# A change to a kernel

A Trainium2 kernel in raw Bass. Each change is traced through the code before it is run; then its result is given, and at the end why.

## The inputs

From the reference program:

~~~python
kernel_name = 'mk_seq_postln_d1_jaxref_r4_cf3726'
_drawn_inputs = setup_inputs
def setup_inputs(seed: int=0):
    np.random.seed(seed)
    _w = jnp.asarray
    def _L0_attn_setup():
        import jax, jax.numpy as jnp
        import numpy as np
        import math
        D_MODEL = 256
        N_HEADS = 16
        D_HEAD = D_MODEL // N_HEADS
        key = jax.random.key(seed)
        k1, k2, k3 = jax.random.split(key, 3)
        x = jax.random.normal(k1, (4, 512, D_MODEL), dtype=jnp.float32)
        s = 1.0 / math.sqrt(D_MODEL)
        W_qkv = jax.random.uniform(k2, (3 * D_MODEL, D_MODEL), jnp.float32, -s, s)
        W_proj = jax.random.uniform(k3, (D_MODEL, D_MODEL), jnp.float32, -s, s)
        return {'x': x, 'W_qkv': W_qkv, 'W_proj': W_proj}
    _L0_attn_in = _L0_attn_setup()
    def _L0_ffn_setup():
        import jax, jax.numpy as jnp
        import numpy as np
        DIM = 256
        HIDDEN = 768
        SCALE = 1.0 / 127.0
        def _dequant(w_int, dtype):
            return w_int.astype(dtype) * jnp.asarray(SCALE, dtype)
        key = jax.random.key(seed)
        k_x, k_g, k_u, k_d = jax.random.split(key, 4)
        x = jax.random.normal(k_x, (4, 512, DIM), dtype=jnp.float32)
        w_gate = jax.random.randint(k_g, (HIDDEN, DIM), -127, 128, dtype=jnp.int32)
        w_up = jax.random.randint(k_u, (HIDDEN, DIM), -127, 128, dtype=jnp.int32)
        w_down = jax.random.randint(k_d, (DIM, HIDDEN), -127, 128, dtype=jnp.int32)
        return {'x': x, 'w_gate': w_gate, 'w_up': w_up, 'w_down': w_down}
    _L0_ffn_in = _L0_ffn_setup()
    _d = {'L0_attn_x': _L0_attn_in['x'], 'L0_attn_W_qkv': _L0_attn_in['W_qkv'], 'L0_attn_W_proj': _L0_attn_in['W_proj'], 'L0_ffn_w_gate': _L0_ffn_in['w_gate'], 'L0_ffn_w_up': _L0_ffn_in['w_up'], 'L0_ffn_w_down': _L0_ffn_in['w_down']}
    _x0 = _d['L0_attn_x']
    _d['L0_attn_x'] = jax.random.normal(jax.random.fold_in(jax.random.key(seed), 1), (8, 1024, 256), dtype=_x0.dtype)
    del _x0
    return _d
def setup_inputs(seed=0):
    import zlib
    import numpy as np
    out = dict(_drawn_inputs(seed))
    spreads = {}
    factors = {}
    for name, (base, spread) in spreads.items():
        noise = np.random.default_rng([zlib.crc32(name.encode()), seed]).standard_normal(out[name].shape)
        drawn = base * np.exp(spread * noise) if base else spread * noise
        out[name] = jnp.asarray(drawn.astype(out[name].dtype))
    for name, factor in factors.items():
        out[name] = (out[name] * factor).astype(out[name].dtype)
    return out
~~~

## The kernel

This version passes the check below. Parts that the changes do not touch are left out, as marked.

~~~python
from contextlib import ExitStack
import concourse.bass as bass
from concourse import mybir
F32 = mybir.dt.float32
BF16 = mybir.dt.bfloat16
F16 = mybir.dt.float16
I32 = mybir.dt.int32
ALU = mybir.AluOpType
ACT = mybir.ActivationFunctionType
AX = mybir.AxisListType
RING = 3
def attention_order(groups, slots, diagonal, units):
# ... lines 13 to 24 left out
    rows, parts, ready, pv_end = {}, {}, {}, {}
# ... lines 26 to 96 left out
def block_kernel(nc, x, w_qkv, w_proj, w_gate, w_up, w_down, out):
    P = 128
    B, T, D = x.shape
    HID = w_gate.shape[0]
    H = 16
    DH = D // H
    NTOK = B * T
    CH = 512
    NCH = NTOK // CH
    TILES = CH // P
    KC = D // P
# ... lines 108 to 113 left out
    SOFT_SCALE = 1.0 / float(DH) ** 0.5
    W_SCALE = 1.0 / 127.0
    LOWEST = -3.0e38
    HI, LO = 0, 1
# ... lines 118 to 137 left out
    def unit_cols(unit):
        return min(QT // 2, unit[1] + 1 - QT // 2 * unit[2])
    def on_diagonal(unit):
        return unit[1] // (QT // 2) == unit[2]
# ... lines 142 to 146 left out
    qk_dram = nc.dram_tensor("qk_parts", [2, 2, D, NTOK], F16, kind="Internal").ap()
    v_dram = nc.dram_tensor("v_rows", [NTOK, D], F32, kind="Internal").ap()
    a_dram = nc.dram_tensor("attn_rows", [NTOK, D], F32, kind="Internal").ap()
    v_tiles = v_dram.rearrange("(c p) d -> p c d", p=P)
    a_tiles = a_dram.rearrange("(c p) d -> p c d", p=P)
    with ExitStack() as ctx:
        def sb(name, shape, dt):
            return ctx.enter_context(nc.sbuf_tensor(name, shape, dt))
        def sem(name):
            return ctx.enter_context(nc.semaphore(name))
        ps = ctx.enter_context(nc.psum_tensor("ps", [P, 8, 512], F32))
        ident = sb("ident", [P, P], F32)
        ident_bf = sb("ident_bf", [P, P], BF16)
# ... lines 160 to 185 stand in the diff
        wgate_b = sb("wgate_b", [P, HC, D], BF16)
        wup_b = sb("wup_b", [P, HC, D], BF16)
        wdown_b = sb("wdown_b", [P, KC, HID], BF16)
        x1 = [sb(f"x1_{i}", [P, TILES, D], F32) for i in range(2)]
        stats = sb("stats", [P, 2, TILES, 6], F32)
        mean_var = sb("mean_var", [P, 2, TILES, 2], F32)
        var_eps = sb("var_eps", [P, 2, TILES], F32)
        rstd = sb("rstd", [P, 2, TILES], F32)
        with ExitStack() as early:
            def sb_early(name, shape, dt):
                return early.enter_context(nc.sbuf_tensor(name, shape, dt))
            wqkv_n = sb_early("wqkv_n", [P, 3 * KC, D], F32)
            wgate_n = sb_early("wgate_n", [P, HC, D], I32)
            wup_n = sb_early("wup_n", [P, HC, D], I32)
            wdown_n = sb_early("wdown_n", [P, KC, HID], I32)
        with ExitStack() as middle:
            def sb_middle(name, shape, dt):
                return middle.enter_context(nc.sbuf_tensor(name, shape, dt))
            q_stack = [sb_middle(f"q_stack{i}", [P, HG // 2, T], F16) for i in range(4)]
            v_flat = [sb_middle(f"v_flat{i}", [P, QT, HG * DH], F32) for i in range(2)]
            k_stack = [sb_middle(f"k_stack{i}", [P, HG // 2, T], F16) for i in range(4)]
            unit_rows = sb_middle("unit_rows", [2, HG // 2, T], F16)
            v_ones = [sb_middle(f"v_ones{i}", [P, QT, HG, 32], F32) for i in range(2)]
            probs = [sb_middle(f"probs{i}", [P, HG, CH], F32) for i in range(RING)]
            row_max = sb_middle("row_max", [P, 2, 2, HG // 2, QT], F32)
            max_parts = sb_middle("max_parts", [P, 3, NM], F16)
            max_rows = sb_middle("max_rows", [3 * NM, P], F16)
            o_sb = sb_middle("o_sb", [P, CH], F32)
# ... lines 214 to 224 stand in the diff
        h_lo = sb("h_lo", [P, HC, CH], F16)
        z_sb = [sb(f"z_sb{i}", [P, TILES, D], F32) for i in range(2)]
        w_loaded = {n: sem(f"w_loaded_{n}") for n in ("qkv", "proj", "gate", "up", "down")}
        consts_ready = sem("consts_ready")
# ... lines 229 to 235 stand in the diff
        pool_passed = sem("pool_passed")
        sp_passed = sem("sp_passed")
        x_loaded = [sem(f"x_loaded{i}") for i in range(4)]
        w_max_done = sem("w_max_done")
        w_max_shared = sem("w_max_shared")
        w_scale_step = sem("w_scale_step")
        x_max_done = sem("x_max_done")
        x_max_shared = sem("x_max_shared")
        scale_step = sem("scale_step")
        scale_ready = sem("scale_ready")
        unit_rows_loaded = sem("unit_rows_loaded")
        xt_ready = sem("xt_ready")
        xt_copied = [sem("xt_copied_act"), sem("xt_copied_dve")]
        qk_ready = sem("qk_ready")
        part_hi_done = sem("part_hi_done")
        qk_bank_free = sem("qk_bank_free")
# ... lines 252 to 275 left out
        y_done = sem("y_done")
# ... lines 277 to 293 left out
        out_stored = [sem(f"out_stored{i}") for i in range(2)]
        def bank_bf(b):
            return ps[:, b, :].bitcast(BF16)
        def bank_flat16(b):
            return ps[:, b, :].bitcast(F16)
        def bank_f16(b):
            return ps[:, b, :].bitcast(F16).rearrange("p (k t) -> p k t", k=KC)
        units = []
# ... lines 302 to 308 stand in the diff
            for kc in range(KC):
                for r in (0, 3):
                    units.append((name, [src[:, r + i, kc * P:(kc + 1) * P] for i in range(3)],
                                  dst[:, kc, r * P:(r + 3) * P]))
# ... lines 313 to 318 stand in the diff
        def unit_bank(unit, b):
            name, tiles, dst = unit
            bank = bank_bf(b) if name in casts else ps[:, b, :]
            return bank[:, 0:len(tiles) * P]
        PAIRS_LOOPED = NCH // 2 - 1
        TURN_HI, TURN_LO = 1, 3
        PAIRS_C = NCH // 2 - 2
        def tile_cols(t):
            return slice(t * P, (t + 1) * P)
        order = attention_order(GROUPS, slots, diagonal,
                                [(unit_cols(u), on_diagonal(u), HG if u[0] is None else 2) for u in max_units])
        after = order.index(("oT", GROUPS - 2, 1)) + 1
        order.insert(after, ("aT",))
        for part in range(2):
            for _ in range(2):
                after = next(k for k in range(after + 1, len(order)) if order[k][0] == "pv")
            order.insert(after + 1, ("pj", part))
# ... lines 336 to 341 left out
        @block.sync
        def _(sp):
            sp.dma_start(wqkv_n[:], w_qkv.rearrange("(r p) d -> p r d", p=P)).then_inc(w_loaded["qkv"], 16)
            for c in range(4):
                sp.dma_start(x_sb[c][:], x_tiles[:, c * TILES:(c + 1) * TILES, :]).then_inc(x_loaded[c], 16)
            sp.dma_start(wproj_n[:], w_proj.rearrange("(r p) d -> p r d", p=P)).then_inc(w_loaded["proj"], 16)
            sp.dma_start(wgate_n[:], w_gate.rearrange("(r p) d -> p r d", p=P)).then_inc(w_loaded["gate"], 16)
            sp.dma_start(wup_n[:], w_up.rearrange("(r p) d -> p r d", p=P)).then_inc(w_loaded["up"], 16)
# ... lines 350 to 357 stand in the diff
                    sp.wait_ge(qk_bank_free, 4 * c + 4 + m + 1)
                    sp.dma_start(
                        qk_dram[m // 2, :, (m % 2) * P:(m % 2 + 1) * P, c * CH:(c + 1) * CH].rearrange("w r t -> r w t"),
                        parts[m][:]).then_inc(parts_stored[m], 16)
                sp.wait_ge(v_copied[0], c + 2)
                sp.wait_ge(v_copied[1], c + 2)
                sp.dma_start(v_tiles[:, c * TILES:(c + 1) * TILES, :], v_sb[c % 2][:]).then_inc(v_stored[c % 2], 16)
            for c in range(NCH - 2):
                chunk_a(c)
            def load_stacks(n, blocks=range(len(PAIRS))):
                b, g = divmod(n, NG)
                for r in blocks:
                    pair = PAIRS[r]
                    for which, stack in ((0, q_stack), (1, k_stack)):
                        src = qk_dram[which, pair[which], g * HG * DH:(g + 1) * HG * DH, b * T:(b + 1) * T]
                        by_side = src.rearrange("(p i r) t -> i r p t", p=HG // 2, i=2)
                        for i in range(2):
                            row = i * SIDE + r * DH
                            sp.dma_start(stack[g][row:row + DH, :, :], by_side[i]).then_inc(stack_loaded[g], 16)
            def load_v(n):
                b, g = divmod(n, NG)
                sp.dma_start(v_flat[n % 2][:], v_tiles[:, b * QT:(b + 1) * QT, g * HG * DH:(g + 1) * HG * DH]
                             ).then_inc(v_loaded[n % 2], 16)
            def load_max_rows(n):
                sp.wait_ge(exp_done, 3 + bank_use["mT", n] + 1)
# ... lines 383 to 388 left out
            def store_attn(n, half):
                b, g = divmod(n, NG)
                sp.wait_ge(s_free, 2 + pair_use["oT", n, half] + 1)
                sp.dma_start(a_tiles[:, b * QT + half * HQ:b * QT + (half + 1) * HQ, g * HG * DH:(g + 1) * HG * DH],
                             attn_sb[half][:].rearrange("p t j d -> p t (j d)")).then_inc(attn_stored[half], 16)
            for m in range(4):
                sp.wait_ge(parts_stored[m], 16 * (T // CH + 1))
            sp.wait_ge(w_cast, 3)
            sp.wait_ge(preset, 4)
            for g in range(4):
                for i in range(2):
                    row = i * SIDE + ROWS
                    sp.dma_start(k_stack[g][row:row + 2, :, :], unit_rows[:]).then_inc(unit_rows_loaded, 16)
# ... lines 402 to 404 left out
            for m in range(4):
                sp.wait_ge(parts_stored[m], 16 * (NCH + 1))
            for par in range(2):
                sp.wait_ge(v_stored[par], 16 * (NCH // 2 + 1))
# ... lines 409 to 413 left out
            def load_xa(c, par):
                sp.dma_start(x_sb[par][:], x_tiles[:, bass.ds(c * TILES, TILES), :]).then_inc(xa_loaded[par], 16)
                sp.dma_start(a_sb[par][:], a_tiles[:, bass.ds(c * TILES, TILES), :]).then_inc(xa_loaded[par], 16)
            for step in order:
                if step[0] == "mT":
                    load_max_rows(step[1])
                elif step[0] == "oT":
                    n, half = step[1:]
                    store_attn(n, half)
                    if (n, half) == (NG, 1):
                        for k in range(2):
                            sp.wait_ge(attn_stored[k], 16 * (NG + 1))
                        load_xa(0, 0)
                        load_xa(1, 1)
                elif step[0] == "pv" and step[2] == NS - 1 and step[1] + NG < GROUPS:
                    sp.wait_ge(pv_done, RING + NS * (step[1] + 1))
                    load_stacks(step[1] + NG)
                elif step[0] == "pv" and step[2] == 1 and step[1] + 2 < GROUPS:
                    sp.wait_ge(v_expanded, step[1] + 1)
                    load_v(step[1] + 2)
            for half in range(2):
                sp.wait_ge(attn_stored[half], 16 * (GROUPS + 1))
            def load_behind(c, par):
                sp.wait_ge(y_done, 2 * c + 2)
                load_xa(c + 2, par)
            def store_out(c, par):
                sp.wait_ge(out_ready, c + 1)
                sp.dma_start(out_tiles[:, bass.ds(c * TILES, TILES), :], z_sb[par][:]).then_inc(out_stored[par], 16)
# ... lines 442 to 450 left out
            for par in range(2):
                sp.wait_ge(out_stored[par], 16 * (NCH // 2 + 1))
        @block.gpsimd
        def _(pool):
            pool.memset(ident[:], 0.0).then_inc(consts_ready, 1)
            pool.wait_ge(consts_ready, 1)
            pool.affine_select(out=ident[:], in_=ident[:], compare_op=ALU.not_equal, fill=1.0, base=0,
                               pattern=[[-1, P]], channel_multiplier=1).then_inc(consts_ready, 1)
            pool.memset(above[:], 0.0).then_inc(consts_ready, 1)
            pool.memset(minus_half[:], -0.5)
            pool.memset(one_of_half[:], 0.0).then_inc(consts_ready, 1)
            pool.wait_ge(consts_ready, 4)
            pool.affine_select(out=above[:], in_=above[:], compare_op=ALU.is_ge, fill=LOWEST,
                               base=0, pattern=[[-1, P + SIDE]], channel_multiplier=1).then_inc(consts_ready, 1)
            pool.tensor_copy(ident_bf[:], ident[:]).then_inc(consts_ready, 1)
            pool.tensor_copy(ident_f16[:], ident[:]).then_inc(consts_ready, 1)
            for h in range(2):
                for i in range(2):
                    side = slice(i * SIDE, (i + 1) * SIDE)
                    pool.wait_ge(consts_ready, 7 + 2 * h + i)
                    pool.tensor_copy(one_of_half[side, h, h * SIDE:(h + 1) * SIDE],
                                     ident[side, side]).then_inc(consts_ready, 1)
            pool.wait_ge(consts_ready, 11)
            def share_x_max(b):
# ... lines 475 to 481 stand in the diff
            for k, (name, n_, b_) in enumerate((("gate", wgate_n, wgate_b), ("up", wup_n, wup_b),
                                                ("down", wdown_n, wdown_b))):
                pool.wait_ge(w_loaded[name], 16)
                pool.tensor_copy(b_[:], n_[:]).then_inc(w_cast, 1)
                pool.wait_ge(w_cast, k + 1)
            for b in range(2, B):
                share_x_max(b)
            for i in range(2):
# ... lines 490 to 521 left out
            def chunk_c(c, has_prev, has_next):
                for hc in range(HC):
# ... lines 524 to 526 left out
                    pool.tensor_tensor(h_lo[:, hc, :], h_sb[hc % 3][:], h_hi[:, hc, :],
                                       ALU.subtract).then_inc(h_lo_done, 1)
                if has_prev:
                    inverse_deviation(1, ln2_step, c - 1)
            chunk_c(0, False, True)
            for c in range(1, NCH - 1):
                chunk_c(c, True, True)
            chunk_c(NCH - 1, True, False)
# ... lines 535 to 566 stand in the diff
            act.sem_inc(o_copied, 1)
            def copy_max_rows(turned, bank):
                act.wait_ge(max_turned, turned)
                act.copy(max_rows[:], bank_flat16(bank)[0:3 * NM, 0:P]).then_inc(exp_done, 1)
            for u, unit in enumerate(late_units):
                act.wait_ge(late_wt_ready, u + 1)
                act.copy(unit[2], unit_bank(unit, 4 + u % 4)).then_inc(late_wt_copied, 1)
            scale_of_batch = act.alloc_register("scale_of_batch")
            act.wait_ge(scale_ready, B)
            def exponential(step):
# ... lines 577 to 582 left out
                act.activation(probs[(NS * n + s) % RING][:, j, 0:w], ps[:, 4 + use % 3, 0:w], ACT.Exp,
                               scale=scale_of_batch).then_inc(exp_done, 1)
            def copy_o(n, half):
                act.wait_ge(pv_done, RING + NS * n + HALF_END[half] + 1)
                act.wait_ge(recip_done, 2 * n + half + 1)
                act.copy(o_sb[:], ps[:, 7, :]).then_inc(o_copied, 1)
            def copy_at(c):
                act.wait_ge(at_ready, 2 * c + 1)
                act.wait_ge(proj_ready, 2 * c + 2)
                act.copy(a_t[:, 0, :], ps[:, 0, :]).then_inc(at_copied[0], 1)
# ... lines 593 to 605 left out
            def split_x1(c, par):
                act.wait_ge(x1_ready, c + 1)
                act.copy(x1_hi_rows[:], x1[par][:]).then_inc(x1_hi_split, 1)
            def x1_high(c):
                act.wait_ge(x1t_ready[0], c + 1)
                act.copy(x1_hi[:], bank_f16(0)).then_inc(x1_done[0], 1)
            def chunk_c(c, par, has_next):
                for hc in range(HC + 1):
                    if hc < HC:
                        act.wait_ge(gate_ready, HC * c + hc + 1)
                        act.wait_ge(h_done, HC * c + hc + 1)
                        act.activation(silu[hc % 2][:], ps[:, 4 + 2 * (hc % 2), :], ACT.Silu,
                                       scale=W_SCALE).then_inc(silu_done, 1)
                    if hc == HC - 1 and has_next:
                        split_x1(c + 1, 1 - par)
                    if hc >= 1:
# ... lines 622 to 624 left out
                        act.copy(h_hi[:, hc - 1, :], h_sb[(hc - 1) % 3][:]).then_inc(h_hi_done, 1)
# ... lines 626 to 628 left out
            for i in range(0, PAIRS_LOOPED):
                for par in range(2):
                    chunk_c(2 * i + par, par, True)
                    x1_high(2 * i + par + 1)
                    copy_at(2 * i + par + 2)
            chunk_c(NCH - 2, 0, True)
            x1_high(NCH - 1)
            chunk_c(NCH - 1, 1, False)
# ... lines 637 to 663 stand in the diff
                dve.tensor_scalar(bits(power), bits(bound), EXPONENT, None, ALU.bitwise_and).then_inc(step, 1)
                dve.tensor_scalar(bits(inverse), bits(bound), EXPONENT, EXPONENT, ALU.bitwise_and,
                                  ALU.bitwise_xor).then_inc(step, 1)
            def scales(b):
                dve.wait_ge(x_max_shared, b + 1)
# ... lines 669 to 710 stand in the diff
            dve.sem_inc(recip_done, 1)
            for half in range(2):
                dve.sem_inc(attn_stored[half], 16)
            dve.wait_ge(consts_ready, 6)
            def row_maxima(step):
                use = pair_use[step]
                p, qt, half = unit = max_units[step[2]]
                w = P * unit_cols(unit)
                banks = ps[:, 2 * (use % 2):2 * (use % 2) + 2, :]
                dve.wait_ge(s_ready, use + 1)
                if p is None:
                    dve.tensor_reduce(row_max[:, half, :, :, qt], banks.rearrange("r i (p k) -> r i p k", p=2)[:, :, :, 0:w],
                                      AX.X, ALU.max).then_inc(s_free, 1)
                else:
                    dve.tensor_reduce(row_max[:, half, :, p, qt], banks[:, :, 0:w], AX.X, ALU.max).then_inc(s_free, 1)
            def split_max(count):
# ... lines 727 to 735 left out
                dve.tensor_scalar(max_parts[:, HI, :], maxima, 1.0 / MAX_UNIT, None, ALU.mult).then_inc(max_step, 1)
                dve.wait_ge(max_step, 2 * count + 2)
                dve.scalar_tensor_tensor(out=max_parts[:, LO, :], in0=maxima, scalar=1.0 / MAX_UNIT,
                                         in1=max_parts[:, HI, :], op0=ALU.mult,
                                         op1=ALU.subtract).then_inc(max_parts_ready, 1)
                dve.wait_ge(max_parts_ready, count + 1)
            def normalise(step):
                use = pair_use[step]
                _, n, half = step
                turned = ps[:, 2 * (use % 2), :].rearrange("p (t j e) -> p t j e", t=HQ, j=HG)
# ... lines 746 to 749 left out
                dve.tensor_tensor(attn_sb[half][:], turned[:, :, :, 0:DH],
                                  recip[:, half].unsqueeze(3).to_broadcast([P, HQ, HG, DH]),
                                  ALU.mult).then_inc(s_free, 1)
            def copy_at(c):
                dve.wait_ge(at_ready, 2 * c + 2)
                dve.wait_ge(proj_ready, 2 * c + 2)
                dve.tensor_copy(a_t[:, 1, :], ps[:, 1, :]).then_inc(at_copied[1], 1)
            def y_bank(c, i, par, k):
# ... lines 758 to 766 stand in the diff
                if TILES - 1 in tiles:
                    last.then_inc(step, 1)
            def ln_variance(ln, step, c):
                dve.wait_ge(step, 3 * c + 1)
                dve.sem_inc(dve_passed, 1)
                for t in range(TILES):
                    last = dve.bn_aggr(mean_var[:, ln, t, :], stats[:, ln, t, :])
                last.then_inc(step, 1)
                dve.wait_ge(step, 3 * c + 2)
                dve.tensor_scalar(var_eps[:, ln, :], mean_var[:, ln, :, 1], EPS, None, ALU.add).then_inc(step, 1)
            def ln_apply(ln, c, buf, done):
                dve.wait_ge(rstd_done[ln], c + 1)
                for t in range(TILES):
                    last = dve.tensor_scalar(buf[:, t, :], buf[:, t, :], mean_var[:, ln, t, 0:1],
                                             rstd[:, ln, t:t + 1], ALU.subtract, ALU.mult)
                last.then_inc(done, 1)
            for step in order:
# ... lines 784 to 789 left out
                elif step[0] == "aT":
# ... lines 791 to 793 left out
                    dve.wait_ge(y_done, 2)
# ... lines 795 to 801 left out
            def z_banks(c, i, par):
                for k in range(2):
# ... lines 804 to 806 left out
                    dve.scalar_tensor_tensor(out=z_sb[par][:, 2 * k:2 * k + 2, :].rearrange("p t d -> p (t d)"),
                                             in0=ps[:, 2 + k, :], scalar=2.0 * W_SCALE,
                                             in1=x1[par][:, 2 * k:2 * k + 2, :].rearrange("p t d -> p (t d)"),
                                             op0=ALU.mult, op1=ALU.add).then_inc(z_done, 1)
            def split_x1(c, par):
                dve.wait_ge(x1_hi_split, c + 1)
                dve.tensor_tensor(x1_lo_rows[:], x1[par][:], x1_hi_rows[:], ALU.subtract).then_inc(x1_lo_split, 1)
            def x1_low(c):
                dve.wait_ge(x1t_ready[1], c + 1)
                dve.tensor_copy(x1_lo[:], bank_f16(1)).then_inc(x1_done[1], 1)
            def hidden(c, hc):
# ... lines 818 to 820 left out
                dve.scalar_tensor_tensor(out=h_sb[hc % 3][:], in0=ps[:, 5 + 2 * (hc % 2), :], scalar=0.5 * W_SCALE,
                                         in1=silu[hc % 2][:], op0=ALU.mult, op1=ALU.mult).then_inc(h_done, 1)
            def chunk_c(c, i, par, has_prev, has_next, has_third):
# ... lines 824 to 831 left out
                if has_next:
                    dve.wait_ge(y_done, 2 * n + 2)
# ... lines 834 to 860 left out
            for c in range(NCH - 3, NCH):
                chunk_c(c, c // 2, c % 2, True, c < NCH - 1, c < NCH - 2)
            z_banks(NCH - 1, PAIRS_LOOPED, 1)
            dve.wait_ge(z_done, 2 * NCH + 2)
            ln_stats(1, ln2_step, NCH - 1, z_sb[1], range(TILES))
            ln_variance(1, ln2_step, NCH - 1)
            ln_apply(1, NCH - 1, z_sb[1], out_ready)
        @block.tensor
        def _(pe):
            def turn_weights(unit, b, ready):
                name, tiles, dst = unit
                for n, tile in enumerate(tiles):
                    last = pe.transpose(unit_bank(unit, b)[:, tile_cols(n)], tile,
                                        ident_bf[:] if name in casts else ident[:])
                last.then_inc(ready, 1)
# ... lines 876 to 911 stand in the diff
                pe.wait_ge(xt_copied[k], NCH + 1)
                pe.wait_ge(v_copied[k], NCH + 1)
            pe.wait_ge(qk_bank_free, 4 * NCH + 4)
            pe.wait_ge(preset, 4)
            pe.wait_ge(consts_ready, 11)
            pe.wait_ge(unit_rows_loaded, 16 * 8)
            pe.sem_inc(pv_done, RING)
            pe.sem_inc(proj_ready, 2)
            def scores_for_max(step):
                use = pair_use[step]
                unit = max_units[step[2]]
                g, (p, qt, half), w = step[1] % NG, unit, P * unit_cols(unit)
# ... lines 924 to 926 left out
                sides = [slice(i * SIDE, (i + 1) * SIDE) for i in range(2)]
                for p, c0 in ((0, 0), (1, CH // 2)) if p is None else ((p, 0),):
                    for i in range(2):
                        rows = slice(i * SIDE, i * SIDE + ROWS)
                        last = pe.matmul(ps[:, 2 * (use % 2) + i, c0:c0 + w], q_stack[g][rows, p, tile_cols(qt)],
                                         k_stack[g][rows, p, half * CH:half * CH + w], start=True,
                                         stop=not on_diagonal(unit))
                    for h, cols in ((0, P), (1, SIDE)) if on_diagonal(unit) else ():
                        for i in range(2):
                            last = pe.matmul(ps[:, 2 * (use % 2) + i, c0 + w - cols:c0 + w], one_of_half[sides[i], h, :],
                                             above[sides[i], i * SIDE:i * SIDE + cols], start=False, stop=h == 1)
                last.then_inc(s_ready, 1)
            def turn_max(step):
# ... lines 940 to 942 left out
                pe.transpose(bank_flat16(bank)[0:3 * NM, 0:P], max_parts[:].rearrange("p a m -> p (a m)"),
                             ident_f16[:]).then_inc(max_turned, 1)
# ... lines 945 to 955 left out
            def values(n, s):
# ... lines 957 to 966 left out
                for j in range(HG):
                    last = pe.matmul(ps[32 * j:32 * j + 32, 7, c0:c0 + w * P], v_ones[n % 2][:, kt, j, :],
                                     probs[(NS * n + s) % RING][:, j, 0:w * P], start=kt == 0, stop=s == HALF_END[half])
                last.then_inc(pv_done, 1)
            def turn_o(step):
# ... lines 972 to 975 left out
                if n == GROUPS - 1:
                    pe.wait_ge(y_done, 2)
                for t in range(HQ):
                    last = pe.transpose(ps[:, 2 * (use % 2), tile_cols(t)], o_sb[:, tile_cols(t)], ident[:])
                last.then_inc(s_ready, 1)
            def turn_late_weights(u):
                name = late_units[u][0]
                pe.wait_ge(w_loaded[name], 16)
                if name in casts:
                    pe.wait_ge(w_cast, casts[name])
                    pe.wait_ge(consts_ready, 6)
# ... lines 987 to 989 left out
            def turn_attn(c, i, par, first=False):
# ... lines 991 to 994 left out
                for kc in range(KC):
                    for t in range(TILES):
                        last = pe.transpose(ps[:, kc, tile_cols(t)], a_sb[par][:, t, kc * P:(kc + 1) * P], ident[:])
                    last.then_inc(at_ready, 1)
            def project(c, tiles=range(TILES)):
                pe.wait_ge(at_copied[0], c + 1)
                pe.wait_ge(at_copied[1], c + 1)
                for t in tiles:
                    for kc in range(KC):
                        last = pe.matmul(ps[:, 2 + t // 2, (t % 2) * D:(t % 2 + 1) * D], a_t[:, kc, tile_cols(t)],
                                         wproj_t[:, kc, :], start=kc == 0, stop=kc == KC - 1)
                    if t % 2:
                        last.then_inc(proj_ready, 1)
# ... lines 1008 to 1031 left out
            def turn_x1(c, part):
                rows, split = ((x1_hi_rows, x1_hi_split), (x1_lo_rows, x1_lo_split))[part]
                pe.wait_ge(split, c + 1)
                for kc in range(KC):
                    for t in range(TILES):
                        last = pe.transpose(bank_f16(part)[:, kc, tile_cols(t)], rows[:, t, kc * P:(kc + 1) * P],
                                            ident_f16[:])
                last.then_inc(x1t_ready[part], 1)
            def chunk_c(c, i, par, has_next, has_third):
                for part in range(2):
                    pe.wait_ge(x1_done[part], c + 1)
                for hc in range(HC):
# ... lines 1044 to 1047 left out
                    for w, bank, ready in ((wgate_t, 4, gate_ready), (wup_t, 5, up_ready)):
                        for kc in range(KC):
                            for part in (x1_hi, x1_lo):
                                last = pe.matmul(ps[:, bank + 2 * (hc % 2), :], w[:, kc, hc * P:(hc + 1) * P], part[:, kc, :],
                                                 start=kc == 0 and part is x1_hi, stop=kc == KC - 1 and part is x1_lo)
                        last.then_inc(ready, 1)
                if has_next:
                    pe.wait_ge(y_done, 2 * c + 4)
                for hc in range(HC):
# ... lines 1057 to 1061 left out
                    for t in range(TILES):
                        for part in (h_hi, h_lo):
                            last = pe.matmul(ps[:, 2 + t // 2, (t % 2) * D:(t % 2 + 1) * D], part[:, hc, tile_cols(t)],
                                             wdown_t[:, hc, :], start=hc == 0 and part is h_hi and t % 2 == 0,
                                             stop=hc == HC - 1 and part is h_lo, skip_group_check=True)
                        if hc == HC - 1 and t % 2:
                            last.then_inc(down_ready, 1)
# ... lines 1069 to 1093 left out
~~~

## The check

Each version is built for the chip and then run in the instruction-level simulator with its race detector on. The run must end, and the outputs must be finite and agree with the reference within bounds. A version can fail by a data race, a semaphore race, a deadlock, NaN or inf, wrong values, a read of memory that it has not written, or a refusal by the build. The simulator fills memory that was never written with NaN and refuses most reads of bytes that still belong to an earlier tile.

## Change 1, to the kernel above

~~~diff
--- before.py
+++ after.py
@@ -160,26 +160,24 @@
         ident_f16 = sb("ident_f16", [P, P], F16)
         above = sb("above", [P, P + SIDE], BF16)
         one_of_half = sb("one_of_half", [P, 2, P], BF16)
-        w_max = sb("w_max", [P, 2], F32)
-        w_max_all = sb("w_max_all", [P, 2], F32)
-        w_power = sb("w_power", [P, 2], F32)
-        w_scale = sb("w_scale", [P, 2], F32)
-        w_power_qk = sb("w_power_qk", [P, 1], F32)
+        w_max = sb("w_max", [P, 1], F32)
+        w_max_all = sb("w_max_all", [P, 1], F32)
+        w_power = sb("w_power", [P, 1], F32)
+        w_scale = sb("w_scale", [P, 1], F32)
         x_max = sb("x_max", [P, NCH], F32)
         x_max_all = sb("x_max_all", [P, NCH], F32)
         x_bound = sb("x_bound", [P, B], F32)
         x_power = sb("x_power", [P, B], F32)
         x_scale = sb("x_scale", [P, B], F32)
-        qk_scale = sb("qk_scale", [P, B, 2], F32)
+        v_scale = sb("v_scale", [P, B], F32)
         exp_scale = sb("exp_scale", [P, B], F32)
         minus_half = sb("minus_half", [P, TILES], F32)
-        wqkv_t = sb("wqkv_t", [P, KC, 3 * D], F32)
+        wqkv_t = [sb(f"wqkv_t_{part}", [P, KC, 3 * D], F16) for part in ("hi", "lo")]
         wproj_t = sb("wproj_t", [P, KC, D], F32)
         wgate_t = sb("wgate_t", [P, KC, HID], BF16)
         wup_t = sb("wup_t", [P, KC, HID], BF16)
         wdown_t = sb("wdown_t", [P, HC, D], BF16)
         x_sb = [sb(f"x_sb{i}", [P, TILES, D], F32) for i in range(4)]
-        x_t = [sb(f"x_t{i}", [P, KC, CH], F32) for i in range(2)]
         parts = [sb(f"parts{i}", [P, 2, CH], F16) for i in range(4)]
         v_sb = [sb(f"v_sb{i}", [P, TILES, D], F32) for i in range(2)]
         wproj_n = sb("wproj_n", [P, KC, D], F32)
@@ -214,11 +212,13 @@
             recip = sb_middle("recip", [P, 2, HQ, HG], F32)
             attn_sb = [sb_middle(f"attn_sb{i}", [P, HQ, HG, DH], F32) for i in range(2)]
         a_sb = v_sb
-        a_t = x_t[0]
+        a_t = sb("a_t", [P, KC, CH], F32)
         x1_hi_rows = sb("x1_hi_rows", [P, TILES, D], F16)
         x1_lo_rows = sb("x1_lo_rows", [P, TILES, D], F16)
         x1_hi = sb("x1_hi", [P, KC, CH], F16)
         x1_lo = sb("x1_lo", [P, KC, CH], F16)
+        x_rows = [x1_hi_rows, x1_lo_rows]
+        x_t = [[x1_hi, x1_lo], [sb("x_t_hi", [P, KC, CH], F16), sb("x_t_lo", [P, KC, CH], F16)]]
         silu = [sb(f"silu{i}", [P, CH], F32) for i in range(2)]
         h_sb = [sb(f"h_sb{i}", [P, CH], F32) for i in range(3)]
         h_hi = sb("h_hi", [P, HC, CH], F16)
@@ -229,7 +229,10 @@
         preset = sem("preset")
         w_cast = sem("w_cast")
         wt_ready = sem("wt_ready")
-        wt_copied = [sem("wt_copied_act"), sem("wt_copied_dve")]
+        wt_hi_split = sem("wt_hi_split")
+        wt_lo_split = sem("wt_lo_split")
+        x_hi_split = sem("x_hi_split")
+        x_lo_split = sem("x_lo_split")
         late_wt_ready = sem("late_wt_ready")
         late_wt_copied = sem("late_wt_copied")
         dve_passed = sem("dve_passed")
@@ -302,7 +305,7 @@
         for kc in range(KC):
             for r in (0, 3):
                 units.append(("qkv", [wqkv_n[:, r + i, kc * P:(kc + 1) * P] for i in range(3)],
-                              wqkv_t[:, kc, r * P:(r + 3) * P]))
+                              slice(r * P, (r + 3) * P)))
         for kc in range(KC):
             units.append(("proj", [wproj_n[:, r, kc * P:(kc + 1) * P] for r in range(KC)], wproj_t[:, kc, :]))
         for name, src, dst in (("gate", wgate_b, wgate_t), ("up", wup_b, wup_t)):
@@ -313,6 +316,7 @@
         for hc in range(0, HC, 2):
             units.append(("down", [wdown_b[:, r, (hc + i) * P:(hc + i + 1) * P] for i in range(2) for r in range(KC)],
                           wdown_t[:, hc:hc + 2, :].rearrange("p a b -> p (a b)")))
+        EARLY_ORDER = (0, 2, 1, 3)
         casts = {"gate": 1, "up": 2, "down": 3}
         early_units = [u for u in units if u[0] == "qkv"]
         late_units = [u for u in units if u[0] != "qkv"]
@@ -350,8 +354,7 @@
             sp.dma_start(wdown_n[:], w_down.rearrange("(r p) d -> p r d", p=P)).then_inc(w_loaded["down"], 16)
             def chunk_a(c):
                 if c + 4 < NCH:
-                    sp.wait_ge(xt_ready, 2 * c + 2)
-                    sp.wait_ge(x_max_done, c + 1)
+                    sp.wait_ge(x_lo_split, c + 1)
                     sp.dma_start(x_sb[c % 4][:], x_tiles[:, (c + 4) * TILES:(c + 5) * TILES, :]
                                  ).then_inc(x_loaded[c % 4], 16)
                 for m in range(4):
@@ -475,7 +478,7 @@
                 pool.wait_ge(x_max_done, 2 * b + 2)
                 pool.partition_all_reduce(x_max_all[:, 2 * b:2 * b + 2], x_max[:, 2 * b:2 * b + 2], P,
                                           bass.bass_isa.ReduceOp.max).then_inc(x_max_shared, 1)
-            pool.wait_ge(w_max_done, 2)
+            pool.wait_ge(w_max_done, 1)
             pool.partition_all_reduce(w_max_all[:], w_max[:], P, bass.bass_isa.ReduceOp.max).then_inc(w_max_shared, 1)
             share_x_max(0)
             share_x_max(1)
@@ -535,32 +538,47 @@
             inverse_deviation(1, ln2_step, NCH - 1)
         @block.scalar
         def _(act):
-            for u in range(0, len(early_units), 2):
-                act.wait_ge(wt_ready, u + 1)
-                act.copy(early_units[u][2], unit_bank(early_units[u], u)).then_inc(wt_copied[0], 1)
             act.sem_inc(xt_copied[0], 1)
             act.sem_inc(v_copied[0], 1)
             for m in range(4):
                 act.sem_inc(parts_stored[m], 16)
-            def copy_xt(c):
+            def split_x_hi(c):
+                act.wait_ge(x_loaded[c % 4], 16 * (c // 4) + 16)
+                act.wait_ge(scale_ready, c // 2 + 1)
+                if c:
+                    act.wait_ge(xt_ready, 2 * c - 1)
+                act.activation(x_rows[HI][:], x_sb[c % 4][:], ACT.Copy,
+                               scale=x_scale[:, c // 2:c // 2 + 1]).then_inc(x_hi_split, 1)
+            def split_w_hi(u):
+                act.wait_ge(wt_ready, u + 1)
+                act.activation(wqkv_t[HI][:, u // 2, early_units[u][2]], unit_bank(early_units[u], 2 + u), ACT.Copy,
+                               scale=w_scale[:]).then_inc(wt_hi_split, 1)
+            def copy_xt_hi(c):
                 act.wait_ge(xt_ready, 2 * c + 1)
                 act.wait_ge(v_ready, 2 * c + 2)
-                act.copy(x_t[c % 2][:, 0, :], ps[:, 0, :]).then_inc(xt_copied[0], 1)
+                act.copy(x_t[c % 2][HI][:], bank_f16(0)).then_inc(xt_copied[0], 1)
             def part_hi(c, m):
                 act.wait_ge(qk_ready, 4 * c + m + 1)
                 act.wait_ge(parts_stored[m], 16 * c + 16)
-                act.activation(parts[m][:, HI, :], ps[:, 2 + m, :], ACT.Copy,
-                               scale=qk_scale[:, c // 2, m // 2:m // 2 + 1]).then_inc(part_hi_done, 1)
+                act.copy(parts[m][:, HI, :], ps[:, 2 + m, :]).then_inc(part_hi_done, 1)
             def chunk_a(c):
                 if c + 1 < NCH:
-                    copy_xt(c + 1)
-                act.wait_ge(scale_ready, c // 2 + 1)
-                for m in range(4):
-                    part_hi(c, m)
+                    split_x_hi(c + 1)
+                part_hi(c, 0)
+                part_hi(c, 1)
+                if c + 1 < NCH:
+                    copy_xt_hi(c + 1)
+                part_hi(c, 2)
+                part_hi(c, 3)
                 act.wait_ge(v_ready, 2 * c + 4 + 1)
                 act.wait_ge(v_stored[c % 2], 16 * (c // 2) + 16)
                 act.copy(v_sb[c % 2][:, 0:2, :].rearrange("p t d -> p (t d)"), ps[:, 6, :]).then_inc(v_copied[0], 1)
-            copy_xt(0)
+            split_x_hi(0)
+            for u in EARLY_ORDER[0:2]:
+                split_w_hi(u)
+            copy_xt_hi(0)
+            for u in EARLY_ORDER[2:4]:
+                split_w_hi(u)
             for c in range(NCH):
                 chunk_a(c)
             act.sem_inc(exp_done, 3)
@@ -637,27 +655,34 @@
         @block.vector
         def _(dve):
             dve.wait_ge(w_loaded["qkv"], 16)
-            for which in range(2):
-                dve.tensor_reduce(w_max[:, which:which + 1], wqkv_n[:, 2 * which:2 * which + 2, :], AX.XY, ALU.max,
-                                  apply_absolute_value=True).then_inc(w_max_done, 1)
+            dve.tensor_reduce(w_max[:], wqkv_n[:], AX.XY, ALU.max, apply_absolute_value=True).then_inc(w_max_done, 1)
             def x_maximum(c):
                 dve.wait_ge(x_loaded[c % 4], 16 * (c // 4) + 16)
                 dve.tensor_reduce(x_max[:, c:c + 1], x_sb[c % 4][:], AX.XY, ALU.max,
                                   apply_absolute_value=True).then_inc(x_max_done, 1)
             x_maximum(0)
             x_maximum(1)
-            for u in range(1, len(early_units), 2):
-                dve.wait_ge(wt_ready, u + 1)
-                dve.tensor_copy(early_units[u][2], unit_bank(early_units[u], u)).then_inc(wt_copied[1], 1)
             dve.sem_inc(xt_copied[1], 1)
             dve.sem_inc(qk_bank_free, 4)
             dve.sem_inc(v_copied[1], 1)
             for par in range(2):
                 dve.sem_inc(v_stored[par], 16)
-            def copy_xt(c):
+            def split_x_lo(c):
+                dve.wait_ge(x_hi_split, c + 1)
+                if c:
+                    dve.wait_ge(xt_ready, 2 * c)
+                dve.scalar_tensor_tensor(out=x_rows[LO][:], in0=x_sb[c % 4][:], scalar=x_scale[:, c // 2:c // 2 + 1],
+                                         in1=x_rows[HI][:], op0=ALU.mult, op1=ALU.subtract).then_inc(x_lo_split, 1)
+            def split_w_lo(n):
+                u = EARLY_ORDER[n]
+                dve.wait_ge(wt_hi_split, n + 1)
+                dve.scalar_tensor_tensor(out=wqkv_t[LO][:, u // 2, early_units[u][2]], in0=unit_bank(early_units[u], 2 + u),
+                                         scalar=w_scale[:], in1=wqkv_t[HI][:, u // 2, early_units[u][2]],
+                                         op0=ALU.mult, op1=ALU.subtract).then_inc(wt_lo_split, 1)
+            def copy_xt_lo(c):
                 dve.wait_ge(xt_ready, 2 * c + 2)
                 dve.wait_ge(v_ready, 2 * c + 2)
-                dve.tensor_copy(x_t[c % 2][:, 1, :], ps[:, 1, :]).then_inc(xt_copied[1], 1)
+                dve.tensor_copy(x_t[c % 2][LO][:], bank_f16(1)).then_inc(xt_copied[1], 1)
             def bits(tile):
                 return tile.bitcast(I32)
             def power_and_inverse(power, inverse, bound, step):
@@ -669,42 +694,50 @@
                 dve.scalar_tensor_tensor(out=x_bound[:, b:b + 1], in0=x_max_all[:, 2 * b:2 * b + 1], scalar=TINY,
                                          in1=x_max_all[:, 2 * b + 1:2 * b + 2], op0=ALU.max,
                                          op1=ALU.max).then_inc(scale_step, 1)
-                dve.wait_ge(scale_step, 3 * b + 1)
+                dve.wait_ge(scale_step, 4 * b + 1)
                 power_and_inverse(x_power[:, b:b + 1], x_scale[:, b:b + 1], x_bound[:, b:b + 1], scale_step)
-                dve.wait_ge(scale_step, 3 * b + 3)
-                dve.tensor_scalar(qk_scale[:, b, :], w_scale[:], x_scale[:, b:b + 1], None, ALU.mult)
-                dve.scalar_tensor_tensor(out=exp_scale[:, b:b + 1], in0=x_power[:, b:b + 1], scalar=w_power_qk[:],
-                                         in1=x_power[:, b:b + 1], op0=ALU.mult, op1=ALU.mult).then_inc(scale_ready, 1)
+                dve.wait_ge(scale_step, 4 * b + 3)
+                dve.tensor_scalar(v_scale[:, b:b + 1], x_power[:, b:b + 1], w_power[:], 0.125, ALU.mult,
+                                  ALU.mult).then_inc(scale_step, 1)
+                dve.wait_ge(scale_step, 4 * b + 4)
+                dve.scalar_tensor_tensor(out=exp_scale[:, b:b + 1], in0=v_scale[:, b:b + 1], scalar=SOFT_SCALE,
+                                         in1=v_scale[:, b:b + 1], op0=ALU.mult, op1=ALU.mult).then_inc(scale_ready, 1)
             def part_lo(c, m):
                 dve.wait_ge(part_hi_done, 4 * c + m + 1)
-                dve.scalar_tensor_tensor(out=parts[m][:, LO, :], in0=ps[:, 2 + m, :],
-                                         scalar=qk_scale[:, c // 2, m // 2:m // 2 + 1], in1=parts[m][:, HI, :],
-                                         op0=ALU.mult, op1=ALU.subtract).then_inc(qk_bank_free, 1)
+                dve.tensor_tensor(parts[m][:, LO, :], ps[:, 2 + m, :], parts[m][:, HI, :],
+                                  ALU.subtract).then_inc(qk_bank_free, 1)
             def chunk_a(c):
                 if c + 1 < NCH:
-                    copy_xt(c + 1)
-                for m in range(4):
-                    part_lo(c, m)
+                    split_x_lo(c + 1)
+                part_lo(c, 0)
+                part_lo(c, 1)
+                if c + 1 < NCH:
+                    copy_xt_lo(c + 1)
+                if c + 3 < NCH:
+                    x_maximum(c + 3)
+                part_lo(c, 2)
+                part_lo(c, 3)
                 dve.wait_ge(v_ready, 2 * c + 4 + 2)
                 dve.wait_ge(v_stored[c % 2], 16 * (c // 2) + 16)
                 dve.tensor_copy(v_sb[c % 2][:, 2:4, :].rearrange("p t d -> p (t d)"),
                                 ps[:, 7, :]).then_inc(v_copied[1], 1)
                 if c % 2 == 0 and c + 2 < NCH:
-                    x_maximum(c + 2)
-                    x_maximum(c + 3)
-                if c % 2 and c + 1 < NCH:
                     scales(c // 2 + 1)
-            copy_xt(0)
             dve.wait_ge(w_max_shared, 1)
             dve.tensor_scalar(w_max[:], w_max_all[:], TINY, None, ALU.max).then_inc(w_scale_step, 1)
             dve.wait_ge(w_scale_step, 1)
             power_and_inverse(w_power[:], w_scale[:], w_max[:], w_scale_step)
             dve.wait_ge(w_scale_step, 3)
             dve.tensor_scalar(w_scale[:], w_scale[:], 2.0, None, ALU.mult).then_inc(w_scale_step, 1)
-            dve.scalar_tensor_tensor(out=w_power_qk[:], in0=w_power[:, 0:1], scalar=SOFT_SCALE / 64.0,
-                                     in1=w_power[:, 1:2], op0=ALU.mult, op1=ALU.mult).then_inc(w_scale_step, 1)
-            dve.wait_ge(w_scale_step, 5)
+            dve.wait_ge(w_scale_step, 4)
             scales(0)
+            split_x_lo(0)
+            split_w_lo(0)
+            split_w_lo(1)
+            copy_xt_lo(0)
+            split_w_lo(2)
+            split_w_lo(3)
+            x_maximum(2)
             for c in range(NCH):
                 chunk_a(c)
             dve.sem_inc(s_free, 2)
@@ -758,9 +791,10 @@
                 if k == 0:
                     dve.wait_ge(xa_loaded[par], 32 * i + 32)
                 dve.wait_ge(proj_ready, 2 * c + 2 + k + 1)
-                dve.tensor_tensor(x1[par][:, 2 * k:2 * k + 2, :].rearrange("p t d -> p (t d)"), ps[:, 2 + k, :],
-                                  x_sb[par][:, 2 * k:2 * k + 2, :].rearrange("p t d -> p (t d)"),
-                                  ALU.add).then_inc(y_done, 1)
+                dve.scalar_tensor_tensor(out=x1[par][:, 2 * k:2 * k + 2, :].rearrange("p t d -> p (t d)"),
+                                         in0=ps[:, 2 + k, :], scalar=v_scale[:, c // 2:c // 2 + 1],
+                                         in1=x_sb[par][:, 2 * k:2 * k + 2, :].rearrange("p t d -> p (t d)"),
+                                         op0=ALU.mult, op1=ALU.add).then_inc(y_done, 1)
             def ln_stats(ln, step, c, buf, tiles):
                 for t in tiles:
                     last = dve.bn_stats(stats[:, ln, t, :], buf[:, t, :])
@@ -876,36 +910,47 @@
             pe.wait_ge(consts_ready, 2)
             pe.wait_ge(w_loaded["qkv"], 16)
             for u, unit in enumerate(early_units):
-                turn_weights(unit, u, wt_ready)
-            pe.wait_ge(wt_copied[0], (len(early_units) + 1) // 2)
-            pe.wait_ge(wt_copied[1], len(early_units) // 2)
+                turn_weights(unit, 2 + u, wt_ready)
             pe.sem_inc(v_ready, 4)
             def turn_x(c):
-                pe.wait_ge(x_loaded[c % 4], 16 * (c // 4) + 16)
+                for part, split in ((HI, x_hi_split), (LO, x_lo_split)):
+                    pe.wait_ge(split, c + 1)
+                    pe.wait_ge(xt_copied[part], c + 1)
+                    for kc in range(KC):
+                        for t in range(TILES):
+                            last = pe.transpose(bank_f16(part)[:, kc, tile_cols(t)],
+                                                x_rows[part][:, t, kc * P:(kc + 1) * P], ident_f16[:])
+                    last.then_inc(xt_ready, 1)
+            def queries_or_keys(c, m):
+                pe.wait_ge(qk_bank_free, 4 * c + m + 1)
                 for kc in range(KC):
-                    pe.wait_ge(xt_copied[kc], c + 1)
-                    for t in range(TILES):
-                        last = pe.transpose(ps[:, kc, tile_cols(t)], x_sb[c % 4][:, t, kc * P:(kc + 1) * P], ident[:])
-                    last.then_inc(xt_ready, 1)
+                    for w, part in ((HI, HI), (HI, LO), (LO, HI)):
+                        last = pe.matmul(ps[:, 2 + m, :], wqkv_t[w][:, kc, m * P:(m + 1) * P], x_t[c % 2][part][:, kc, :],
+                                         start=kc == 0 and (w, part) == (HI, HI),
+                                         stop=kc == KC - 1 and w == LO)
+                last.then_inc(qk_ready, 1)
             def chunk_a(c):
+                pe.wait_ge(xt_copied[0], c + 2)
+                pe.wait_ge(xt_copied[1], c + 2)
+                queries_or_keys(c, 0)
+                queries_or_keys(c, 1)
                 if c + 1 < NCH:
                     turn_x(c + 1)
-                pe.wait_ge(xt_copied[0], c + 2)
-                pe.wait_ge(xt_copied[1], c + 2)
-                for m in range(4):
-                    pe.wait_ge(qk_bank_free, 4 * c + m + 1)
-                    for kc in range(KC):
-                        last = pe.matmul(ps[:, 2 + m, :], wqkv_t[:, kc, m * P:(m + 1) * P], x_t[c % 2][:, kc, :],
-                                         start=kc == 0, stop=kc == KC - 1)
-                    last.then_inc(qk_ready, 1)
+                queries_or_keys(c, 2)
+                queries_or_keys(c, 3)
                 for k in range(2):
                     pe.wait_ge(v_copied[k], c + 1)
                     for t in (2 * k, 2 * k + 1):
                         for kc in range(KC):
-                            last = pe.matmul(ps[:, 6 + k, (t % 2) * D:(t % 2 + 1) * D], x_t[c % 2][:, kc, tile_cols(t)],
-                                             wqkv_t[:, kc, 2 * D:3 * D], start=kc == 0, stop=kc == KC - 1)
+                            for part, w in ((HI, HI), (HI, LO), (LO, HI)):
+                                last = pe.matmul(ps[:, 6 + k, (t % 2) * D:(t % 2 + 1) * D],
+                                                 x_t[c % 2][part][:, kc, tile_cols(t)], wqkv_t[w][:, kc, 2 * D:3 * D],
+                                                 start=kc == 0 and (part, w) == (HI, HI),
+                                                 stop=kc == KC - 1 and part == LO)
                     last.then_inc(v_ready, 1)
+            pe.wait_ge(consts_ready, 7)
             turn_x(0)
+            pe.wait_ge(wt_lo_split, len(early_units))
             for c in range(NCH):
                 chunk_a(c)
             for k in range(2):
~~~

### Trace

1. The diff, hunk by hunk.
- Tensors: the `w_*` tiles shrink to `[P, 1]` and `w_power_qk` goes. `qk_scale` becomes `v_scale`. `wqkv_t` becomes an F16 hi/lo pair, and the F32 `x_t` pair goes.
- After the `middle` block: `a_t` becomes its own tile. `x_rows` names `x1_hi_rows, x1_lo_rows`. `x_t` names `x1_hi, x1_lo` and two new F16 tiles.
- Semaphores: `wt_copied` goes; `wt_hi_split`, `wt_lo_split`, `x_hi_split`, `x_lo_split` come.
- Units: qkv units carry a column slice, and `EARLY_ORDER = (0, 2, 1, 3)` appears.
- SP: the reload of `x_sb` waits on `x_lo_split`.
- Pool: `w_max_done` is awaited at 1.
- ACT and DVE: weights and x are split into F16 halves, and parts lose their scale. `scales` takes four steps, `y_bank` multiplies by `v_scale`.
- PE: early weight turns move to banks 2 to 5, x turns become F16, and each product takes three matmuls.

2. Scale arithmetic. `inverse` is the exponent field xored with its mask, so biased b becomes 255 - b and `x_scale` = 2/`x_power`. `w_scale` is doubled again, so it is 4/`w_power`. Projections therefore carry 8/(x_power * w_power), and `v_scale` = x_power * w_power * 0.125 undoes that. `exp_scale` is `SOFT_SCALE` times its square, which is right for q times k. The values v keep the factor through attention and projection, and `y_bank` removes it with `v_scale[:, c // 2:...]`. With T = 1024 and CH = 512 there are two chunks per batch, so index c // 2 is right.

3. Scale semaphores. `scales(b)` adds one (bound), two (power and inverse) and one (`v_scale`), which is four, matching `4 * b + 1`, `+3` and `+4`. For the weights, the steps are 1, then 2 and 3, then 4, matching the final wait of 4. `w_max_done` gets a single increment and Pool waits for 1. These counts agree.

4. Weight splits. PE fills banks 2..5 with units 0..3. ACT handles 0, 2, 1, 3 and DVE follows in the same order with `wt_hi_split, n + 1`, so the two never hold the same bank. `pe.wait_ge(wt_lo_split, len(early_units))` waits for 4 before queries write bank 2. That closes the bank reuse and both `wqkv_t` halves.

5. Reuse of `x_rows[HI]`. `split_x_hi(c)` waits for `xt_ready, 2 * c - 1`, which is the HI turn of chunk c - 1. DVE's `split_x_lo(c - 1)` also reads `x_rows[HI]`; is it finished? For c = 2, ACT has passed `part_hi(0, 2)`, whose `qk_ready` 3 comes after PE ran `turn_x(1)` with `x_lo_split` at 2. That orders it, and the same holds for c = 15.

6. For c = 1 there is no earlier `part_hi`. ACT runs `split_x_hi(0)`, four `split_w_hi`, `copy_xt_hi(0)`, then `split_x_hi(1)`. Its waits are `x_loaded[0]`, `x_loaded[1]`, `scale_ready` 1, `xt_ready` 1, `wt_ready` and `v_ready` 2. `scale_ready` 1 is raised before `split_x_lo(0)`, and `xt_ready` 1 needs only `x_hi_split`. No printed wait puts the DVE read of `x_rows[HI]` ahead of ACT's overwrite. In time the DVE read probably finishes first, but the order is missing.

7. Where do the new phase-one buffers live? `early` holds `wqkv_n`, `wgate_n`, `wup_n`, `wdown_n`, each 6144 bytes per partition, and is left before `middle` opens. `middle` is left before `a_t = sb("a_t", ...)`. A tensor is given back on leaving its context, so later tensors take those same bytes. The code counts on this: SP waits `w_cast, 3` before it loads `unit_rows` into `k_stack`.

8. Laid out from the start of that shared region: `a_t` 0..4096, `x1_hi_rows` 4096..6144, `x1_lo_rows` 6144..8192, `x1_hi` 8192..10240, `x1_lo` 10240..12288, `x_t_hi` and `x_t_lo` to 16384. `wqkv_n` is 0..6144, `wgate_n` 6144..12288, `wup_n` 12288..18432. Before the change these F16 tiles served only the last phase; the old `x_t` was allocated ahead of `early` and clear of it. Now `x_rows` and `x_t` are written while the raw weights are live.

9. Is that ordered? `split_x_hi(0)` writes bytes of `wqkv_n` rows 4 and 5. It waits for `scale_ready`, which follows DVE and Pool, but not for PE, whose turns of units 1 and 3 read those rows. `split_w_hi`, with its `wt_ready` wait, comes afterwards on ACT. So that pair is unordered.

10. `split_x_lo(0)` writes the `wgate_n` bytes. DVE waits only on `x_hi_split` there, not on `w_loaded["gate"]` nor on `w_cast`. The DMA into `wgate_n`, and Pool's `pool.tensor_copy(b_[:], n_[:])`, are both unordered with it. `copy_xt_hi(0)` writes `x1_hi` over `wgate_n` as well. Whichever lands last, gate weights or x rows are corrupted.

11. The far end may have the same trouble. `q_stack1`, 2 x 1024 F16 or 4096 bytes, falls on 4096..8192, the `x_rows` bytes. SP leaves its `chunk_a` loop after chunk 13, when `split_x_hi(15)` may still be pending; the exact place of the stack loads is left out. The finding does not need it.

12. Space and operands. `wqkv_t` stays at 6144 bytes; 8192 bytes of `x_t` become 4096 of `a_t` plus 4096 of new F16. F16 turns into a bitcast bank with `ident_f16` have the form of `turn_x1`, and the added `consts_ready` wait of 7 covers that tile. Scalar pointers are `[P, 1]` F32. No refusal shows.

13. Ranking. The semaphores advance, so a hang is not expected. Unordered accesses to the same SBUF bytes arise in the first chunk: `wqkv_n` and `wgate_n` against the split rows, and also `x_rows[HI]` at c = 1. The overlap depends on the allocator reusing freed bytes, but the c = 1 gap does not. The damaged gate weights would give wrong values later, behind the race. The forecast is a data race.

Verdict before the run: it fails with a data race (chance of passing: 5 in 100).

### Result

The version failed with a data race.

~~~text
RaceCondition: Single-core race (core 0)
WRITE(x1_hi_rows) without proper synchronization with prior op READ(wqkv_n) which is PE instruction #5, but this WRITE is only synchronized with PE instructions through #0.
Prior Instruction I-10309 :  PE Matmult out=[dt.float32@ps_set+1664:[[4096, 128], [1, 128]]] in=[dt.float32@ident_set:[[128, 128], [1, 128]], dt.float32@wqkv_n_set+1024:[[1536, 128], [1, 128]]] start_tensor_calc=True stop_tensor_calc=True is_transpose=True tile_size=(128, 128) tile_position=(0, 0) 
Current Instruction I-2060 : ACT Activation wait:S[scale_ready]>=1 out=[dt.float16@x1_hi_rows_set:[[1024, 128], [1, 1024]]] in=[dt.float32@x_sb0_set:[[1024, 128], [1, 1024]], 0, dt.float32@x_scale_set:[[8, 128], [1, 1]], 0] func=ActivationFunctionType.Copy  update:S[x_hi_split]++1
~~~

## Trying a fix

Step 9 found it: I-2060, waiting only for `scale_ready` 1, writes `x1_hi_rows` over `wqkv_n` row 4 (offset 1024), read by PE #5. A repair needs storage outside the shared region for all phase-one tiles and `a_t`, plus step 6's missing `x_lo_split` wait.

~~~diff
--- before.py
+++ after.py
@@ -190,4 +190,11 @@
         var_eps = sb("var_eps", [P, 2, TILES], F32)
         rstd = sb("rstd", [P, 2, TILES], F32)
+        a_t = sb("a_t", [P, KC, CH], F32)
+        x1_hi_rows = sb("x1_hi_rows", [P, TILES, D], F16)
+        x1_lo_rows = sb("x1_lo_rows", [P, TILES, D], F16)
+        x1_hi = sb("x1_hi", [P, KC, CH], F16)
+        x1_lo = sb("x1_lo", [P, KC, CH], F16)
+        x_rows = [x1_hi_rows, x1_lo_rows]
+        x_t = [[x1_hi, x1_lo], [sb("x_t_hi", [P, KC, CH], F16), sb("x_t_lo", [P, KC, CH], F16)]]
         with ExitStack() as early:
             def sb_early(name, shape, dt):
@@ -213,11 +220,4 @@
             attn_sb = [sb_middle(f"attn_sb{i}", [P, HQ, HG, DH], F32) for i in range(2)]
         a_sb = v_sb
-        a_t = sb("a_t", [P, KC, CH], F32)
-        x1_hi_rows = sb("x1_hi_rows", [P, TILES, D], F16)
-        x1_lo_rows = sb("x1_lo_rows", [P, TILES, D], F16)
-        x1_hi = sb("x1_hi", [P, KC, CH], F16)
-        x1_lo = sb("x1_lo", [P, KC, CH], F16)
-        x_rows = [x1_hi_rows, x1_lo_rows]
-        x_t = [[x1_hi, x1_lo], [sb("x_t_hi", [P, KC, CH], F16), sb("x_t_lo", [P, KC, CH], F16)]]
         silu = [sb(f"silu{i}", [P, CH], F32) for i in range(2)]
         h_sb = [sb(f"h_sb{i}", [P, CH], F32) for i in range(3)]
@@ -548,4 +548,5 @@
                 if c:
                     act.wait_ge(xt_ready, 2 * c - 1)
+                    act.wait_ge(x_lo_split, c)
                 act.activation(x_rows[HI][:], x_sb[c % 4][:], ACT.Copy,
                                scale=x_scale[:, c // 2:c // 2 + 1]).then_inc(x_hi_split, 1)
~~~

The moved tiles share no bytes with `early` or `middle`. The added wait puts `split_x_lo(c - 1)` before the overwrite; that split needs no later ACT step, so no cycle arises. By the printed shapes about 89 KB persist and `middle` adds about 78 KB, under the roughly 208 KiB available. Later tiles such as `silu` and `h_lo` now fall on other `middle` bytes; their first writes follow PE work, so a race there looks unlikely. Left-out lines keep some doubt. Chance of passing: 83 in 100.

The patched version passed the check.

The run confirms the move of the seven tiles and the wait together, neither alone; the patched version was not run on a chip. It cures the overlap and gives up sharing: 16384 bytes now stay allocated while `early` and `middle` are live. Naming `a_t` among what the repair needs overstates the need: `a_t` is no phase-one tile, and neither the message nor the run shows its move to be needed. That the first write of `h_lo` follows PE work rested on left-out waits.

## Why change 1 failed

The rule, from code and message: bytes of a closed context can be reused, and the allocation does not order users on different engines; waits must. Before the change the x turns filled an `x_t` allocated ahead of `early`, and the `x1_` tiles came into use later. A chip is exposed too: the overview page of the Trainium skill calls unsynced access to the same memory a real hazard. Pool's gate cast would likely read overwritten weights (not run).

The trace in hindsight. The forecast of a data race was right. Steps 7 to 9 decided it; step 9 names the very write and the PE read of rows 4 and 5. Step 10 is false in one part: it calls Pool's gate cast unordered with `split_x_lo(0)`. Pool reaches the cast only after `share_x_max(1)`, which waits for `x_max_done` 4, and DVE raises that in `chunk_a(0)` with `x_maximum(3)`, after `split_x_lo(0)`. The cast is therefore ordered behind the overwrite; the DMA into `wgate_n` is unordered, as the step says. The result settles the doubt in step 13 over the allocator reusing freed bytes.

The second fault, in step 6, stands in the code though the message does not reach it; the patched version closes it with `act.wait_ge(x_lo_split, c)`, which no run tested alone. The gate overlap of step 10 goes with the move. Step 11 rested partly on left-out stack loads, and "probably finishes first" in step 6 was a guess. Step 6 also gives ACT's order wrongly: two `split_w_hi` calls come before `copy_xt_hi(0)` and two after it, which leaves the gap as it is.

To carry over. When a late-phase tile is given an earlier use, find where it is allocated relative to closed contexts, and check that waits, directly or through a chain, order its first new write after every reader and writer of the tensors that held those bytes. Check as well that tensors which take those bytes afterwards are first written after its last use there.
